# A change to a kernel

A Trainium2 kernel in raw Bass. Each change is traced through the code before it is run; then its result is given, and at the end why.

## The inputs

From the reference program:

~~~python
kernel_name = 'mk_sandwich_d1_jaxref_r4_185ccd'
_drawn_inputs = setup_inputs
def setup_inputs(seed: int=0):
    np.random.seed(seed)
    _w = jnp.asarray
    def _L0_attn_setup():
        import jax, jax.numpy as jnp
        import numpy as np
        EMBED = 1024
        HEADS = 16
        HEAD_DIM = EMBED // HEADS
        ROT = 64
        B, S = (1, 512)
        MASK_VAL = -1000000000.0
        def _rotate_every_two(x):
            r = jnp.stack((x[..., 1::2], x[..., ::2]), axis=-1)
            return r.reshape(x.shape)
        def _fixed_pos_embedding(seq_len, rot_dim):
            inv_freq = 1.0 / 10000.0 ** (jnp.arange(0, rot_dim, 2, dtype=jnp.float32) / rot_dim)
            t = jnp.arange(seq_len, dtype=jnp.float32)
            sinusoid = jnp.einsum('i,j->ij', t, inv_freq)
            return (jnp.sin(sinusoid), jnp.cos(sinusoid))
        def _apply_rotary(x, sin, cos):
            sin = jnp.repeat(sin[None, :, None, :], 2, axis=3)
            cos = jnp.repeat(cos[None, :, None, :], 2, axis=3)
            return x * cos + _rotate_every_two(x) * sin
        key = jax.random.key(seed)
        ks = jax.random.split(key, 5)
        sc = 0.02
        return {'hidden_states': jax.random.normal(ks[0], (B, S, EMBED), jnp.float32), 'Wq': jax.random.normal(ks[1], (EMBED, EMBED), jnp.float32) * sc, 'Wk': jax.random.normal(ks[2], (EMBED, EMBED), jnp.float32) * sc, 'Wv': jax.random.normal(ks[3], (EMBED, EMBED), jnp.float32) * sc, 'Wo': jax.random.normal(ks[4], (EMBED, EMBED), jnp.float32) * sc}
    _L0_attn_in = _L0_attn_setup()
    def _L0_ffn_setup():
        import jax, jax.numpy as jnp
        import numpy as np
        ALPHA = 32
        R = 16
        SCALING = ALPHA / R
        key = jax.random.key(seed)
        k1, k2, k3, k4 = jax.random.split(key, 4)
        B_, S, D = (4, 512, 1024)
        H, r, O = (8, R, 1024)
        x = jax.random.normal(k1, (B_, S, D), dtype=jnp.float32)
        A = jax.random.normal(k2, (H, r, D), dtype=jnp.float32) * 0.02
        Bm = jax.random.normal(k3, (H, O, r), dtype=jnp.float32) * 0.02
        Wr = jax.random.normal(k4, (H, D), dtype=jnp.float32) * 0.02
        br = jnp.zeros((H,), dtype=jnp.float32)
        return {'x': x, 'A': A, 'B': Bm, 'Wr': Wr, 'br': br}
    _L0_ffn_in = _L0_ffn_setup()
    _d = {'L0_attn_hidden_states': _L0_attn_in['hidden_states'], 'L0_attn_Wq': _L0_attn_in['Wq'], 'L0_attn_Wk': _L0_attn_in['Wk'], 'L0_attn_Wv': _L0_attn_in['Wv'], 'L0_attn_Wo': _L0_attn_in['Wo'], 'L0_ffn_A': _L0_ffn_in['A'], 'L0_ffn_B': _L0_ffn_in['B'], 'L0_ffn_Wr': _L0_ffn_in['Wr'], 'L0_ffn_br': _L0_ffn_in['br']}
    _x0 = _d['L0_attn_hidden_states']
    _d['L0_attn_hidden_states'] = jax.random.normal(jax.random.fold_in(jax.random.key(seed), 1), (4, 512, 1024), dtype=_x0.dtype)
    del _x0
    return _d
def setup_inputs(seed=0):
    import zlib
    import numpy as np
    out = dict(_drawn_inputs(seed))
    spreads = {'L0_ffn_br': (0.0, 0.1)}
    factors = {}
    for name, (base, spread) in spreads.items():
        noise = np.random.default_rng([zlib.crc32(name.encode()), seed]).standard_normal(out[name].shape)
        drawn = base * np.exp(spread * noise) if base else spread * noise
        out[name] = jnp.asarray(drawn.astype(out[name].dtype))
    for name, factor in factors.items():
        out[name] = (out[name] * factor).astype(out[name].dtype)
    return out
~~~

## The kernel

This version passes the check below. Parts that the changes do not touch are left out, as marked.

~~~python
from contextlib import ExitStack
import concourse.bass as bass
from concourse import mybir
F32 = mybir.dt.float32
F32R = mybir.dt.float32r
ALU = mybir.AluOpType
ACT = mybir.ActivationFunctionType
AX = mybir.AxisListType
P = 128
EMBED = 1024
SEQ = 512
BATCHES = 4
HEADS = 16
DH = EMBED // HEADS
TOKENS = BATCHES * SEQ
KC = EMBED // P
PAIRS = HEADS // 2
QT = SEQ // P
STEPS = 2 * QT
HALVES = 2
# ... lines 21 to 27 stand in the diff
HR = EXPERTS * RANK
# ... lines 29 to 42 left out
WO_AT = {STEPS * WO_EARLY + 4: 0} | {WO_SLOT + s: c for s, c in ((4, 1), (9, 2), (10, 3), (12, 4), (13, 5), (16, 6), (17, 7))}
WO_POOL_AT = {STEPS * WO_EARLY + 6: 0} | {WO_SLOT + s: c for s, c in ((6, 1), (9, 2), (10, 3), (13, 4), (16, 5), (17, 6), (18, 7))}
# ... lines 45 to 51 stand in the diff
        def sb(stack, name, shape, dt=F32):
            return stack.enter_context(nc.sbuf_tensor(name, shape, dt))
        def sem(name):
            return ctx.enter_context(nc.semaphore(name))
        bank = [ctx.enter_context(nc.psum_tensor(f"bank{i}", [P, 512], F32)) for i in range(8)]
        grp_ps = bank[0:2]
        sc_ps = bank[2:4]
        pt_ps = bank[4:6]
        o_ps = bank[6]
        tr_ps = bank[7]
# ... lines 62 to 65 left out
        sL.close()
        big_hi = sb(ctx, "big_hi", [P, 8192], F32R)
# ... lines 68 to 76 stand in the diff
        sA = ExitStack()
        xin = sb(sA, "xin", [P, 2, EMBED])
# ... lines 79 to 86 left out
        ident = sb(ctx, "ident", [P, P])
# ... lines 88 to 104 left out
        sB = ExitStack()
# ... lines 106 to 108 left out
        w_sum = sb(sB, "w_sum", [P, EMBED])
        rope = sb(sB, "rope", [P, SEQ])
# ... lines 111 to 125 stand in the diff
        hold_lo = xn[:, 1, :].rearrange("p (c t) -> p c t", c=KC)
# ... lines 127 to 135 stand in the diff
        br_sb = sb(sC, "br_sb", [P, ARW])
# ... lines 137 to 157 left out
        x1_shifted = sb(sC, "x1_shifted", [P, EMBED])
# ... lines 159 to 165 stand in the diff
        ln_stat = sem("ln_stat")
# ... lines 167 to 170 left out
        tr_done = sem("tr_done")
        tr_hi = sem("tr_hi")
        tr_lo = sem("tr_lo")
        v_hi_done = sem("v_hi_done")
# ... lines 175 to 184 stand in the diff
        qk_hi_done = sem("qk_hi_done")
# ... lines 186 to 195 left out
        pv_done = sem("pv_done")
        olow_done = sem("olow_done")
        osum_done = sem("osum_done")
# ... lines 199 to 247 left out
        def late(count, first):
            return not isinstance(count, int) or count >= first
        def real(u):
            return not isinstance(u, int) or 0 <= u < UNITS
        def trailing(u, s, lag):
            at = s - lag
            a, q = u - 1 + at // STEPS, at % STEPS
            return a, q, STEPS * a + q
        def x_fill(batch, c):
            return CHUNKS * batch + c
        def x_count(u, half, ahead):
# ... lines 259 to 266 stand in the diff
            return u == 1 if isinstance(u, int) and u < 2 else ahead and not (isinstance(u, int) and u == 2 * AHEAD + 1)
        def ahead_tile(u):
            return u + EARLY - 2
        def x_buffer(n):
            if not isinstance(n, int) or n >= EARLY:
                return xin[:, 0, :], x_in[0], 16 * (n - EARLY // 2 - 1)
            if n % 4 in (2, 3):
# ... lines 274 to 280 stand in the diff
                slot(0, 1, half)
# ... lines 282 to 317 left out
        def _(sp):
# ... lines 319 to 325 left out
            def hold_x(n, kept_before):
                sp.wait_ge(tr_lo, kept_before + 2)
                for kept, staged in zip(xT_hold, (hold_hi, hold_lo)):
# ... lines 329 to 346 stand in the diff
                    batch = 2 * half + b
                    sp.dma_start(scratch[2 * pair + h, :, batch * SEQ:(batch + 1) * SEQ],
                                 o_sum[:, h, :]).then_inc(o_out[h], 16)
            def load_wo(c):
                if c == 0:
# ... lines 352 to 360 stand in the diff
                    sp.wait_ge(oT_lo_done, t - 1)
# ... lines 362 to 371 left out
            load_w(0, 0, 0)
# ... lines 373 to 381 stand in the diff
                u = 2 * pair + b + UPH * half
                crossing = isinstance(pair, int) and pair == 0
                stored = (PAIRS - 1, half - 1) if crossing else (pair - 1, half)
# ... lines 385 to 390 stand in the diff
                    load_x(ahead_tile(u) + 1)
# ... lines 392 to 397 left out
                if isinstance(u, int) and u == UNITS - 2:
                    for h in range(2):
                        sp.wait_ge(w_sum_done[h], 2 * PAIRS)
                        sp.wait_ge(o_out[h], 16 * UPH)
                    load_oT(0, 0)
                    load_oT(1, 1)
# ... lines 404 to 411 stand in the diff
                        load_wo(c)
# ... lines 413 to 415 left out
                if isinstance(u, int) and u == UNITS + 1:
                    sp.wait_ge(s_done, STEPS * UNITS)
                    sp.wait_ge(neg_done, STEPS * UNITS)
                    sp.dma_start(ar_raw[:, :, :], ar).then_inc(ffn_in, 16)
# ... lines 420 to 427 stand in the diff
            run_slots(sp, slot)
            sp.wait_ge(pv_done, HEADS * BATCHES)
            for h in range(2):
                sp.wait_ge(o_out[h], 16 * UNITS)
            def turn(t, i):
                more = tiled(t + 2) and not (isinstance(t, int) and t >= TILES - 2)
# ... lines 434 to 458 left out
        def _(pool):
# ... lines 460 to 476 left out
            def w_pairs(m, n):
                pool.wait_ge(w_in[m], 16 * n + 16)
                if m == 1:
                    pool.wait_ge(w_lo_done[0], n + 1)
                elif late(n, 1):
                    pool.wait_ge(w_lo_done[1], n)
                even, odd = w_raw[:, m, 0:EMBED:2], w_raw[:, m, 1:EMBED:2]
                pool.tensor_tensor(w_sum[:, 0:EMBED:2], even, odd, ALU.add)
# ... lines 485 to 508 stand in the diff
                    if isinstance(u, int) and u == UNITS and s in (4, 5):
# ... lines 510 to 512 left out
                    if isinstance(u, int) and u == UNITS + 1 and s == 3:
                        pool.wait_ge(bt_hi_done, 1)
                        pool.tensor_tensor(bt_lo, bt_raw, bt_hi.bitcast(F32), ALU.subtract).then_inc(bt_lo_done, 1)
# ... lines 516 to 557 left out
        def _(act):
# ... lines 559 to 565 left out
            def x_normal(n):
                act.wait_ge(ln_dve, LN_STEPS * (n + 1))
                if isinstance(n, int) and 2 <= n < EARLY:
                    act.wait_ge(tr_done, x_fill((n - 2) // 4, 2 * ((n - 2) % 4) + 1) + 1)
                normal(xn[:, n % 2 if isinstance(n, int) and n < EARLY else 0, :], x_buffer(n)[0]).then_inc(normed, 1)
            def x_chunk(batch, c):
                act.wait_ge(tr_done, x_fill(batch, c) + 1)
# ... lines 573 to 591 stand in the diff
                    n = P * (q % QT + 1)
# ... lines 593 to 596 left out
            def pt_high(u, s):
                a, q, g = trailing(u, s, 3)
                if real(a):
# ... lines 600 to 603 left out
                    act.activation(pT_hi[:, h, 0:i + 1, P * i:P * i + P],
                                   pt_ps[q % 2][:, 0:P * (i + 1)].rearrange("p (j t) -> p j t", j=i + 1),
                                   ACT.Copy).then_inc(pt_hi_done, 1)
            def q_high(u, b):
                act.wait_ge(rot_done, 2 * u + 1)
                if late(u, 2):
                    act.wait_ge(s_done, STEPS * (u - 1))
                for h in range(2):
                    own = slice(DH * h, DH * h + DH)
                    act.activation(q_hl[own, b, h, :], rot[own, :], ACT.Copy).then_inc(qk_hi_done, 1)
            def k_high(u, b, h):
                own, other = slice(DH * h, DH * h + DH), slice(DH * (1 - h), DH * (1 - h) + DH)
# ... lines 616 to 636 stand in the diff
                ln_start(6)
# ... lines 638 to 644 left out
                k_high(0, 0, 1)
# ... lines 646 to 661 stand in the diff
                    if s == 1 and real(u - 2):
                        o_lower(u - 2, 0)
# ... lines 664 to 678 stand in the diff
                    if b == 1 and s == 4 and not (isinstance(u, int) and u >= UNITS - 1):
# ... lines 680 to 689 stand in the diff
                    if isinstance(u, int) and u == UNITS + 1:
# ... lines 691 to 694 left out
                        if s == 3:
                            act.wait_ge(ffn_in, 32)
                            act.activation(ar_hi, ar_raw[:, :, :], ACT.Copy).then_inc(ffn_hi_done, 1)
                            o_lower(u - 2, 1)
                        if s == 4:
# ... lines 700 to 706 stand in the diff
                act.activation(wo_hi[c], wo_raw[c], ACT.Copy).then_inc(wo_hi_done, 1)
            def oT_high(t, i, count):
                act.wait_ge(oT_in[i], count)
                if late(t, 2):
                    act.wait_ge(y_done, t - 1)
                act.activation(oT_hi[:, i, :, :], oT[:, i, :, :], ACT.Copy).then_inc(oT_hi_done, 1)
# ... lines 713 to 729 left out
            for c in range(4, CHUNKS):
# ... lines 731 to 739 stand in the diff
                act.wait_ge(x2t_done, 2 * t + k + 1)
                if late(t, 1) and k == 0:
                    act.wait_ge(low_done, t)
                act.activation(x2T_hi[:, 4 * k:4 * k + 4, :], x2_bank(t, k)[:, :].rearrange("p (c t) -> p c t", c=4),
                               ACT.Copy).then_inc(x2T_hi_done, 1)
            def shift(dst):
                return act.activation(dst, dst, ACT.Identity, bias=nmr_last[:, 0:1], scale=1.0)
            def mixture(t, i):
# ... lines 748 to 757 left out
                else:
                    first = normal(res[:, i, half(0)], e_bank(t, 0)[:, :])
# ... lines 760 to 816 left out
        def _(dve):
# ... lines 818 to 850 left out
            def x_chunk(batch, c):
                dve.wait_ge(tr_hi, x_fill(batch, c) + 1)
                at = (slice(None), batch % 2, slice(4 * (c % 2), 4 * (c % 2) + 4),
# ... lines 854 to 856 left out
            def hold_chunk(u, c, half, ahead):
# ... lines 858 to 860 left out
                at = (slice(None), slice(PART * c, PART * c + PART), slice(None))
# ... lines 862 to 887 left out
            def pt_low(u, s):
                a, q, g = trailing(u, s, 3)
                if real(a):
                    i, h = q % QT, q // QT
                    dve.wait_ge(pt_hi_done, g + 1)
                    at = (slice(None), h, slice(0, i + 1), slice(P * i, P * i + P))
                    dve.tensor_tensor(pT_lo[at], pt_ps[q % 2][:, 0:P * (i + 1)].rearrange("p (j t) -> p j t", j=i + 1),
# ... lines 895 to 905 stand in the diff
                dve.tensor_tensor(q_hl[other, b, h, :], rot[own, :], q_hl[own, b, h, :].bitcast(F32),
                                  ALU.subtract).then_inc(qk_lo_done, 1)
            def k_low(u, b, h):
                own = slice(DH * h, DH * h + DH)
# ... lines 910 to 926 stand in the diff
                rotate(0, 0, 0)
# ... lines 928 to 938 left out
            def slot(pair, b, half, ahead=False):
# ... lines 940 to 944 left out
                for s in range(STEPS):
# ... lines 946 to 951 stand in the diff
                        if s in (4, 5):
# ... lines 953 to 957 left out
                        pt_low(u, s)
# ... lines 959 to 966 stand in the diff
# ... lines 967 to 1049 left out
            x_half(6, 0)
# ... lines 1051 to 1057 stand in the diff
                dve.wait_ge((e0_done, e_done)[k], t + 1)
                half_stats(k, e_bank(t, k)[:, :])
            def e_scale(t, i):
# ... lines 1061 to 1065 left out
                dve.tensor_tensor(nmr[:, :], nm3[:, :], nm1[:, i:i + 1], ALU.add).then_inc(shifted, 1)
# ... lines 1067 to 1178 left out
            dve.scalar_tensor_tensor(out=res[:, 1, half(1)], in0=e_bank(last, 1)[:, :], scalar=rstd_last[:, 0:1],
                                     in1=x1_shifted[:, half(1)], op0=ALU.mult, op1=ALU.add).then_inc(last_sum, 1)
            dve.wait_ge(last_res, 1)
            dve.tensor_tensor(res[:, 1, half(0)], res[:, 1, half(0)], x1_shifted[:, half(0)], ALU.add).then_inc(last_add, 1)
        @block.tensor
        def _(pe):
            def products(dst, terms, first, last):
                for n, (lhsT, rhs) in enumerate(terms):
                    mm = pe.matmul(dst, lhsT, rhs, start=first and n == 0, stop=last and n == len(terms) - 1)
                return mm
# ... lines 1189 to 1195 stand in the diff
                for k in range(4):
                    col = P * (4 * (c % 2) + k)
                    last = pe.transpose(x_bank(batch, c)[:, P * k:P * k + P], xn[:, c // 2 % 2, col:col + P], ident[:, :])
                last.then_inc(tr_done, 1)
            def warm(count):
                for _ in range(count):
                    pe.matmul(grp_ps[1][:, :], q_hl[:, 0, 0, 0:P], q_hl[:, 0, 0, :], start=True, stop=True)
# ... lines 1203 to 1210 stand in the diff
                for k in range(PART):
# ... lines 1212 to 1253 stand in the diff
                    ab = (b + 1 + (s - 1) // STEPS) % 2
# ... lines 1255 to 1279 left out
            def attend(a, b, h):
                if real(a):
                    g = STEPS * a + QT * h + QT - 1
# ... lines 1283 to 1299 stand in the diff
                    if isinstance(t, int) and t == 0:
                        pe.wait_ge(rot_done, 2 * UNITS)
                    pe.wait_ge(oT_hi_done, t + 1)
                    pe.wait_ge(oT_lo_done, t + 1)
                    if isinstance(t, int) and t == 1:
# ... lines 1305 to 1312 stand in the diff
                    if isinstance(t, int) and t == 0 and k == 0:
                        pe.wait_ge(wo_hi_done, c + 1)
                        pe.wait_ge(wo_lo_done, c + 1)
                    cols = slice(512 * k, 512 * k + 512)
# ... lines 1317 to 1322 left out
                    last.then_inc(y0_done, 1)
# ... lines 1324 to 1341 stand in the diff
                        attend(u - 2, b, 1)
# ... lines 1343 to 1356 left out
            for n, count in enumerate((6, 7, 4, 0)):
# ... lines 1358 to 1370 stand in the diff
                elif not (final(t) and k == 1):
                    pe.wait_ge(x2T_hi_done, 2 * t + k)
                    pe.wait_ge(x2T_lo_done, 2 * t + k)
                src = x1_of(t, i)
# ... lines 1375 to 1398 left out
            def experts_half(t, k):
# ... lines 1400 to 1408 left out
                cols = slice(512 * k, 512 * k + 512)
# ... lines 1410 to 1482 left out
    wqkv = np.ascontiguousarray(np.stack([pair_blocks(w) for w in (L0_attn_Wq, L0_attn_Wk, L0_attn_Wv)]))
# ... lines 1484 to 1507 left out
~~~

## The check

Each version is built for the chip and then run in the instruction-level simulator with its race detector on. The run must end, and the outputs must be finite and agree with the reference within bounds. A version can fail by a data race, a semaphore race, a deadlock, NaN or inf, wrong values, a read of memory that it has not written, or a refusal by the build. The simulator fills memory that was never written with NaN and refuses most reads of bytes that still belong to an earlier tile.

## Change 1, to the kernel above

~~~diff
--- before.py
+++ after.py
@@ -21,7 +21,6 @@
 UNITS = PAIRS * BATCHES
 UPH = UNITS // HALVES
 GROUP_MM = 3 * KC
-MM_STEP = 3 * GROUP_MM // STEPS
 TILES = TOKENS // P
 EXPERTS = 8
 RANK = 16
@@ -45,7 +44,8 @@
 EARLY = TILES // 2
 AHEAD = EARLY // 2
 PART = KC // 2
-HOLD_AT = (4, 7)
+HOLD_AT = (1, 3)
+QUAD = 4
 X_BANKS = (4, 5, 6, 7, 2, 3)
 def sandwich_kernel(nc, x, wqkv, wo, ar, bt, br, cos, sin, scratch, out):
     with ExitStack() as ctx:
@@ -68,9 +68,14 @@
         big_lo = sb(ctx, "big_lo", [P, 8192], F32R)
         xT_hi = big_hi[:, :].rearrange("p (b c t) -> p b c t", b=2, c=KC)
         xT_lo = big_lo[:, :].rearrange("p (b c t) -> p b c t", b=2, c=KC)
-        w_raw = sb(ctx, "w_raw", [P, 3, EMBED])
-        w_hi = sb(ctx, "w_hi", [P, 3, EMBED], F32R)
-        w_lo = sb(ctx, "w_lo", [P, 3, EMBED], F32R)
+        w_raw = sb(ctx, "w_raw", [P, 2, EMBED])
+        w_hi = sb(ctx, "w_hi", [P, 2, EMBED], F32R)
+        w_lo = sb(ctx, "w_lo", [P, 2, EMBED], F32R)
+        wv_hi = sb(ctx, "wv_hi", [P, 2, EMBED], F32R)
+        sV = ExitStack()
+        wv_raw = sb(sV, "wv_raw", [P, 2, EMBED])
+        sV.close()
+        wv_lo = sb(ctx, "wv_lo", [P, 2, EMBED], F32R)
         oT_hi = w_hi[:, 0:2, :].rearrange("p i (c t) -> p i c t", c=KC)
         oT_lo = w_lo[:, 0:2, :].rearrange("p i (c t) -> p i c t", c=KC)
         xT_hold = [nc.dram_tensor(f"xT_hold_{n}", (P, KC, 2 * SEQ), F32, kind="Internal").ap() for n in ("hi", "lo")]
@@ -111,15 +116,17 @@
         rot = sb(sB, "rot", [P, SEQ])
         mask = sb(sB, "mask", [P, SEQ])
         v_hl = sb(sB, "v_hl", [P, 2, QT, 2, 2 * DH], F32R)
-        raw = sb(sB, "raw", [P, SEQ])
         sign = sb(sB, "sign", [P, 1])
         prob = sb(sB, "prob", [P, 4, SEQ])
-        pT_hi = sb(sB, "pT_hi", [P, 2, QT, SEQ], F32R)
-        pT_lo = sb(sB, "pT_lo", [P, 2, QT, SEQ], F32R)
+        sH = ExitStack()
+        holes = sb(sH, "holes", [P, 4, QT, SEQ])
+        sH.close()
+        pT = sb(sB, "pT", [P, 4, QT, SEQ], F32R)
+        pT_hi, pT_lo = pT[:, 0:2, :, :], pT[:, 2:4, :, :]
         nmax = sb(sB, "nmax", [P, 4])
         rsum = sb(sB, "rsum", [P, 4])
         rinv = sb(sB, "rinv", [P, 4])
-        o_low = sb(sB, "o_low", [DH, SEQ])
+        o_low = holes[0:DH, :, 1, 0:P]
         o_sum = sb(sB, "o_sum", [DH, 2, SEQ])
         low_masked = sb(sB, "low_masked", [P, P])
         hold_hi = xin[:, 1, :].rearrange("p (c t) -> p c t", c=KC)
@@ -127,9 +134,9 @@
         sB.close()
         sC = ExitStack()
         xres = land[:, EMBED * (KC - 2):EMBED * KC].rearrange("p (i n) -> p i n", i=2)
-        bt_raw = w_raw[:, 2, :]
-        bt_hi = w_hi[:, 2, :]
-        bt_lo = w_lo[:, 2, :]
+        bt_raw = wv_raw[:, 1, :]
+        bt_hi = wv_hi[:, 0, :]
+        bt_lo = wv_lo[:, 0, :]
         x1 = sb(sC, "x1", [P, 2, EMBED])
         x1_last = sb(sC, "x1_last", [P, EMBED])
         ar_raw = sb(sC, "ar_raw", [P, KC, ARW])
@@ -159,7 +166,11 @@
         sC.close()
         tables_in = sem("tables_in")
         x_in = [sem(f"x_in{i}") for i in range(4)]
-        w_in = [sem(f"w_in{m}") for m in range(3)]
+        w_in = [sem(f"w_in{m}") for m in range(2)]
+        wv_in = [sem(f"wv_in{p}") for p in range(2)]
+        wv_hi_done = sem("wv_hi_done")
+        wv_lo_done = sem("wv_lo_done")
+        v_sum_done = sem("v_sum_done")
         consts = sem("consts")
         eps_set = sem("eps_set")
         k_zeroed = sem("k_zeroed")
@@ -175,10 +186,9 @@
         v_lo_done = sem("v_lo_done")
         held = sem("held")
         xT_in = [sem(f"xT_in{i}") for i in range(4)]
-        w_hi_done = [sem(f"w_hi_done{m}") for m in range(3)]
-        w_lo_done = [sem(f"w_lo_done{m}") for m in range(3)]
+        w_hi_done = [sem(f"w_hi_done{m}") for m in range(2)]
+        w_lo_done = [sem(f"w_lo_done{m}") for m in range(2)]
         grp_done = sem("grp_done")
-        v_read = sem("v_read")
         w_sum_done = [sem(f"w_sum_done{m}") for m in range(2)]
         rope_set = sem("rope_set")
         rot_done = sem("rot_done")
@@ -259,8 +269,31 @@
             if ahead:
                 return 2 * CHUNKS + 2 * (u - 2)
             return 2 * CHUNKS if half == 0 and isinstance(u, int) and u < 2 else 4 * CHUNKS
-        def v_fill(u, half, ahead):
-            return u - 1 + x_count(u, half, ahead)
+        def v_job(m):
+            return m // QUAD, m % QUAD // 2, 2 * (m % 2)
+        def v_bank(m):
+            return o_ps if m == 0 else tr_ps
+        def v_summed_in(u):
+            return [0, 1] if u == 0 else [u + 1] if u < UNITS - 1 else []
+        def v_read_in(u):
+            return [0, 1] if u == 1 else [u] if 2 <= u < UNITS else []
+        def v_pair(m, p, lo):
+            g, b, j = v_job(m)
+            d = slice(DH * lo, DH * lo + DH)
+            if p == 0:
+                return v_hl[:, b, j:j + 2, :, d]
+            if b == 0 and j == 0 and g % 2:
+                return pT[:, :, 3, 2 * P:3 * P].rearrange("p (t h) d -> p t h d", t=2)[:, :, :, d]
+            return pT[:, j:j + 2, 3 if b else 2, 0:2 * P].rearrange("p t (h d) -> p t h d", h=2)[:, :, :, d]
+        def v_sums(m, p):
+            return v_bank(m)[:, :].rearrange("p (t q h d) -> p t q h d", t=2, q=2, h=2)[:, :, p, :, :]
+        def v_tile(a, j, h):
+            g, p, b = a // QUAD, a % QUAD // 2, a % 2
+            if p == 0:
+                return v_hl[:, b, j, h, :]
+            if b == 0 and j < 2 and g % 2:
+                return pT[:, 2 * j + h, 3, 2 * P:3 * P]
+            return pT[:, j, 3 if b else 2, P * h:P * h + P]
         def x_chunks(u, s):
             return ([], [0, 1], [], [2, 3], [4, 5], [6, 7], [], [])[s] if isinstance(u, int) and u == 0 else []
         def prepares(u, ahead):
@@ -274,7 +307,7 @@
                 return prob[:, 2 * (n % 4) - 4:2 * (n % 4) - 2, :].rearrange("p a b -> p (a b)"), x_in[n % 4], 16 * (n // 4) + 16
             return xin[:, n % 4, :], x_in[n % 4], 16 * (n // 4) + 16
         def x_bank(batch, c):
-            return bank[X_BANKS[x_fill(batch, c) % len(X_BANKS)]]
+            return bank[X_BANKS[c % len(X_BANKS)] if batch == 0 else 2 + c % 4]
         def run_slots(eng, slot):
             for half in range(HALVES):
                 slot(0, 0, half)
@@ -329,18 +362,20 @@
                     sp.dma_start(kept[:, :, bass.ds((n - EARLY) * P, P)], staged).then_inc(held, 16)
             def load_xT(b):
                 sp.wait_ge(held, 32 * EARLY + 32)
-                sp.wait_ge(grp_done, 3 * (UPH - 2 + b) + 3)
+                sp.wait_ge(grp_done, 2 * (UPH - 2 + b) + 2)
+                sp.wait_ge(v_sum_done, UPH - 2 + 2 * b)
                 for i in range(2):
                     for kept, xT in zip(xT_hold, (xT_hi, xT_lo)):
                         sp.dma_start(xT[:, b, PART * i:PART * i + PART, :].bitcast(F32), kept[:, PART * i:PART * i + PART, SEQ * b:SEQ * b + SEQ]
                                      ).then_inc(xT_in[2 * b + i], 16)
             def load_w(m, n, pair):
-                if late(n, 1) and m < 2:
+                if late(n, 1):
                     sp.wait_ge(w_sum_done[m], n)
-                elif late(n, 1):
-                    sp.wait_ge(w_hi_done[m], n)
-                    sp.wait_ge(w_lo_done[m], n)
                 sp.dma_start(w_raw[:, m, :], wqkv[m, pair, :, :]).then_inc(w_in[m], 16)
+            def load_wv(g, p):
+                if g > 0:
+                    sp.wait_ge(v_sum_done, QUAD * g)
+                sp.dma_start(wv_raw[:, p, :], wqkv[2, (2 * g + p) % PAIRS, :, :]).then_inc(wv_in[p], 16)
             def store_o(u, pair, b, half, h):
                 if real(u):
                     sp.wait_ge(osum_done, 2 * u + h + 1)
@@ -352,9 +387,11 @@
                     sp.wait_ge(held, 32 * EARLY + 32)
                     sp.wait_ge(normed, TILES)
                 elif c == 2:
-                    sp.wait_ge(grp_done, 3 * (UNITS - 1))
+                    sp.wait_ge(grp_done, 2 * (UNITS - 1))
+                    sp.wait_ge(v_sum_done, UNITS - 2)
                 elif c == 6:
-                    sp.wait_ge(grp_done, 3 * UNITS)
+                    sp.wait_ge(grp_done, 2 * UNITS)
+                    sp.wait_ge(v_sum_done, UNITS)
                 sp.dma_start(wo_raw[c], wo[c * P:(c + 1) * P, :]).then_inc(wo_in[c], 16)
             def load_oT(t, i):
                 if late(t, 2):
@@ -373,9 +410,10 @@
             load_x(2)
             load_x(3)
             sp.dma_start(rope[:, :], cos).then_inc(tables_in, 16)
-            sp.dma_start(raw[:, :], sin).then_inc(tables_in, 16)
+            sp.dma_start(rot[:, :], sin).then_inc(tables_in, 16)
             load_w(1, 0, 0)
-            load_w(2, 0, 0)
+            load_wv(0, 0)
+            load_wv(0, 1)
             for n in range(4, EARLY):
                 load_x(n)
             def slot(pair, b, half, ahead=False):
@@ -385,6 +423,9 @@
                 more = b == 0 and not (isinstance(u, int) and u >= UNITS - 2)
                 n = pair + PAIRS * half + 1
                 nxt = (pair + 1) % PAIRS if isinstance(pair, int) else pair + 1
+                if u % QUAD == QUAD - 1 and u < UNITS - 1:
+                    load_wv(u // QUAD + 1, 0)
+                    load_wv(u // QUAD + 1, 1)
                 if isinstance(u, int) and u in (UPH - 1, UPH):
                     load_xT(u - UPH + 1)
                 if prepares(u, ahead):
@@ -404,8 +445,7 @@
                 if isinstance(u, int) and u == UNITS - 1:
                     for c in range(2, 6):
                         load_wo(c)
-                    sp.wait_ge(w_hi_done[2], 2 * PAIRS)
-                    sp.wait_ge(w_lo_done[2], 2 * PAIRS)
+                    sp.wait_ge(v_sum_done, UNITS)
                     sp.dma_start(bt_raw, bt).then_inc(bt_in, 16)
                 if isinstance(u, int) and u == UNITS:
                     for c in range(6, KC):
@@ -420,8 +460,6 @@
                     sp.dma_start(br_sb[:, HR:ARW], br).then_inc(ffn_in, 16)
                     load_oT(3, 1)
                 store_o(u - 2, stored[0], b, stored[1], 0)
-                if more:
-                    load_w(2, n, nxt)
                 store_o(u - 2, stored[0], b, stored[1], 1)
                 if ahead:
                     hold_x(ahead_tile(u), x_count(u, half, ahead))
@@ -485,24 +523,28 @@
                 pool.tensor_tensor(w_sum[:, 1:EMBED:2], even, odd, ALU.subtract).then_inc(w_sum_done[m], 1)
             def w_low(m, n):
                 pool.wait_ge(w_hi_done[m], n + 1)
-                src = w_sum[:, :] if m < 2 else w_raw[:, m, :]
-                pool.tensor_tensor(w_lo[:, m, :], src, w_hi[:, m, :].bitcast(F32), ALU.subtract
+                pool.tensor_tensor(w_lo[:, m, :], w_sum[:, :], w_hi[:, m, :].bitcast(F32), ALU.subtract
                                    ).then_inc(w_lo_done[m], 1)
+            def wv_low(g, p):
+                pool.wait_ge(wv_hi_done, 2 * g + p + 1)
+                pool.tensor_tensor(wv_lo[:, p, :], wv_raw[:, p, :], wv_hi[:, p, :].bitcast(F32), ALU.subtract
+                                   ).then_inc(wv_lo_done, 1)
             for m in range(2):
                 w_pairs(m, 0)
                 w_low(m, 0)
-            w_low(2, 0)
+            wv_low(0, 0)
+            wv_low(0, 1)
             def slot(pair, b, half, ahead=False):
                 u = 2 * pair + b + UPH * half
                 n = pair + PAIRS * half
                 for s in range(STEPS):
                     divide(u, s)
-                    if s == 1 and b == 0 and real(u) and late(n, 1):
-                        w_low(2, n)
+                    if u % QUAD == QUAD - 1 and u < UNITS - 1 and s in (3, 4):
+                        wv_low(u // QUAD + 1, s - 3)
                     if b == 1 and not (isinstance(u, int) and u >= UNITS - 1):
-                        if s in (2, 5):
-                            w_pairs(s // 5, n + 1)
-                        if s in (4, 7):
+                        if s in (1, 6):
+                            w_pairs(s // 6, n + 1)
+                        if s in (5, 7):
                             w_low(s // 7, n + 1)
                     if isinstance(u, int) and STEPS * u + s == STEPS * UNITS - 5:
                         oT_low(0, 0)
@@ -573,19 +615,19 @@
                 dst = xT_hi[:, batch % 2, 4 * (c % 2):4 * (c % 2) + 4, P * (c // 2):P * (c // 2) + P]
                 act.activation(dst, x_bank(batch, c)[:, :].rearrange("p (c t) -> p c t", c=4), ACT.Copy).then_inc(tr_hi, 1)
             def hold_chunk(u, c, fill):
-                act.wait_ge(tr_done, fill + c + 2)
+                act.wait_ge(tr_done, fill + c + 1)
                 if c == 0:
                     act.wait_ge(held, 32 * (u - 1))
                 act.activation(hold_hi[:, PART * c:PART * c + PART, :].bitcast(F32R),
                                tr_ps[:, :].rearrange("p (c t) -> p c t", c=PART), ACT.Copy).then_inc(tr_hi, 1)
             def w_high(m, n):
-                if m < 2:
-                    act.wait_ge(w_sum_done[m], n + 1)
-                else:
-                    act.wait_ge(w_in[m], 16 * n + 16)
+                act.wait_ge(w_sum_done[m], n + 1)
                 if late(n, 1):
-                    act.wait_ge(grp_done, 6 * n - 2 + m)
-                act.activation(w_hi[:, m, :], w_sum[:, :] if m < 2 else w_raw[:, m, :], ACT.Copy).then_inc(w_hi_done[m], 1)
+                    act.wait_ge(grp_done, 4 * n - 1 + m)
+                act.activation(w_hi[:, m, :], w_sum[:, :], ACT.Copy).then_inc(w_hi_done[m], 1)
+            def wv_high(g, p):
+                act.wait_ge(wv_in[p], 16 * g + 16)
+                act.activation(wv_hi[:, p, :], wv_raw[:, p, :], ACT.Copy).then_inc(wv_hi_done, 1)
             def exponent(u, s):
                 a, q, g = trailing(u, s, 1)
                 if real(a):
@@ -616,21 +658,17 @@
                 act.wait_ge(rot_done, 2 * u + 2)
                 act.activation(k_hh[other, b, h, :], rot[own, :], ACT.Copy)
                 act.activation(k_hh[own, b, h, :], rot[own, :], ACT.Copy).then_inc(qk_hi_done, 1)
-            def v_raw(u, b):
-                act.wait_ge(grp_done, 3 * u + 3)
-                act.activation(raw[:, :], grp_ps[b][:, :], ACT.Copy).then_inc(v_read, 1)
-            def v_high(u, b, fill):
-                act.wait_ge(tr_done, fill + 1)
-                if late(u, 2):
-                    act.wait_ge(pv_done, 2 * (u - 1))
-                act.activation(v_hl[:, b, :, :, 0:DH].rearrange("p j h d -> p (j h) d"),
-                               tr_ps[:, :].rearrange("p (j d) -> p j d", d=DH), ACT.Copy).then_inc(v_hi_done, 1)
+            def v_high(m, p):
+                act.wait_ge(v_sum_done, m + 1)
+                if m > 2:
+                    act.wait_ge(pv_done, 2 * (m - 2))
+                act.activation(v_pair(m, p, 0), v_sums(m, p), ACT.Copy).then_inc(v_hi_done, 1)
             def o_lower(a, h):
                 n = 2 * a + h
                 act.wait_ge(pv_done, n + 1)
                 if late(n, 1):
                     act.wait_ge(osum_done, n)
-                act.activation(o_low[:, :], o_ps[DH:2 * DH, :], ACT.Copy).then_inc(olow_done, 1)
+                act.activation(o_low, o_ps[DH:2 * DH, :].rearrange("p (a n) -> p a n", a=4), ACT.Copy).then_inc(olow_done, 1)
             def first_slot():
                 x_chunk(1, 0)
                 x_chunk(1, 1)
@@ -646,16 +684,16 @@
             def slot(pair, b, half, ahead=False):
                 u = 2 * pair + b + UPH * half
                 n = pair + PAIRS * half
-                fill = v_fill(u, half, ahead)
+                fill = x_count(u, half, ahead)
                 if isinstance(u, int) and u == 0:
                     first_slot()
                     return
                 for s in range(STEPS):
+                    if s == 0:
+                        for m in v_read_in(u):
+                            v_high(m, 0)
+                            v_high(m, 1)
                     exponent(u, s)
-                    if s == 0 and real(u - 1):
-                        v_raw(u - 1, 1 - b)
-                    if s == 2 and real(u - 1):
-                        v_high(u - 1, 1 - b, fill)
                     if prepares(u, ahead) and s == 6:
                         ln_start(ahead_tile(u) + 1)
                     pt_high(u, s)
@@ -664,15 +702,15 @@
                     if s == 5 and real(u - 2) and not (isinstance(u, int) and u > UNITS):
                         o_lower(u - 2, 1)
                     if real(u):
-                        if s == 0 and b == 0 and late(n, 1):
-                            w_high(2, n)
+                        if u % QUAD == QUAD - 1 and u < UNITS - 1 and s in (2, 3):
+                            wv_high(u // QUAD + 1, s - 2)
                         if s == 3:
                             q_high(u, b)
                         if s == 6:
                             k_high(u, b, 0)
                             k_high(u, b, 1)
                         if b == 1 and not (isinstance(u, int) and u == UNITS - 1):
-                            if s == 6:
+                            if s == 7:
                                 w_high(1, n + 1)
                     if ahead and s in HOLD_AT:
                         hold_chunk(u, HOLD_AT.index(s), fill)
@@ -680,10 +718,10 @@
                         w_high(0, n + 1)
                     if prepares(u, ahead) and s == 7:
                         if ahead:
-                            act.wait_ge(tr_done, fill + 3)
+                            act.wait_ge(tr_done, fill + 2)
                         x_normal(ahead_tile(u) + 1)
                     if isinstance(u, int) and u == UNITS - 1 and s in (3, 6):
-                        act.wait_ge(grp_done, 3 * u + s // 3)
+                        act.wait_ge(grp_done, 2 * u + s // 3)
                         oT_high(s // 6, s // 6, 16)
                     if isinstance(u, int) and STEPS * u + s in WO_AT:
                         wo_high(WO_AT[STEPS * u + s])
@@ -700,7 +738,7 @@
                             ln_start(ln_second(0))
                     if isinstance(u, int) and u == UNITS and s == 5:
                         act.wait_ge(bt_in, 16)
-                        act.wait_ge(grp_done, 3 * UNITS)
+                        act.wait_ge(v_sum_done, UNITS)
                         act.activation(bt_hi, bt_raw, ACT.Copy).then_inc(bt_hi_done, 1)
             def wo_high(c):
                 act.wait_ge(wo_in[c], 16)
@@ -731,9 +769,10 @@
                 x_chunk(0, c)
             w_high(1, 0)
             ln_start(4)
-            w_high(2, 0)
+            wv_high(0, 0)
             x_normal(4)
             ln_start(5)
+            wv_high(0, 1)
             x_normal(5)
             run_slots(act, slot)
             def x2T_high(t, k):
@@ -895,11 +934,11 @@
                                       pT_hi[at].bitcast(F32), ALU.subtract).then_inc(pt_lo_done, 1)
             def rotate(u, b, k):
                 m = 2 * u + k
-                dve.wait_ge(grp_done, 3 * u + k + 1)
+                dve.wait_ge(grp_done, 2 * u + k + 1)
                 if late(m, 1):
                     dve.wait_ge(qk_hi_done, 4 * u + 2 * k)
                     dve.wait_ge(qk_lo_done, 4 * u + 2 * k)
-                dve.tensor_tensor(rot[:, :], grp_ps[(b + k) % 2][:, :], rope[:, :], ALU.mult).then_inc(rot_done, 1)
+                dve.tensor_tensor(rot[:, :], grp_ps[k][:, :], rope[:, :], ALU.mult).then_inc(rot_done, 1)
             def q_low(u, b, h):
                 own, other = slice(DH * h, DH * h + DH), slice(DH * (1 - h), DH * (1 - h) + DH)
                 dve.wait_ge(qk_hi_done, 4 * u + 1 + h)
@@ -910,17 +949,16 @@
                 dve.wait_ge(qk_hi_done, 4 * u + 3 + h)
                 dve.tensor_tensor(k_lo[own, b, h, :], rot[own, :], k_hh[own, b, h, :].bitcast(F32), ALU.subtract
                                   ).then_inc(qk_lo_done, 1)
-            def v_low(u, b):
-                dve.wait_ge(v_hi_done, u + 1)
-                dve.tensor_tensor(v_hl[:, b, :, :, DH:2 * DH].rearrange("p j h d -> p (j h) d"),
-                                  tr_ps[:, :].rearrange("p (j d) -> p j d", d=DH),
-                                  v_hl[:, b, :, :, 0:DH].rearrange("p j h d -> p (j h) d").bitcast(F32),
-                                  ALU.subtract).then_inc(v_lo_done, 1)
+            def v_low(m, p):
+                dve.wait_ge(v_hi_done, 2 * m + 2)
+                dve.tensor_tensor(v_pair(m, p, 1), v_sums(m, p), v_pair(m, p, 0).bitcast(F32), ALU.subtract
+                                  ).then_inc(v_lo_done, 1)
             def o_add(a, h):
                 dve.wait_ge(olow_done, 2 * a + h + 1)
                 if late(a, 1):
                     dve.wait_ge(o_out[h], 16 * a)
-                dve.tensor_tensor(o_sum[:, h, :], o_ps[0:DH, :], o_low[:, :], ALU.add).then_inc(osum_done, 1)
+                dve.tensor_tensor(o_sum[:, h, :].rearrange("p (a n) -> p a n", a=4),
+                                  o_ps[0:DH, :].rearrange("p (a n) -> p a n", a=4), o_low, ALU.add).then_inc(osum_done, 1)
             def first_slot():
                 x_half(6, 1)
                 ln_variance(6)
@@ -946,6 +984,10 @@
                     negate(u, s)
                     if not closing or (u == UNITS and s == 0):
                         pt_low(u, s - 1)
+                    if s == 0:
+                        for m in v_read_in(u):
+                            v_low(m, 0)
+                            v_low(m, 1)
                     if s == 0 and real(u - 1):
                         k_low(u - 1, 1 - b, 1)
                     if real(u):
@@ -959,8 +1001,6 @@
                     if real(u):
                         if s in (3, 6):
                             rotate(u, b, s // 6)
-                    if s == 2 and real(u - 1):
-                        v_low(u - 1, 1 - b)
                     if s == 1 and real(u - 2):
                         o_add(u - 2, 0)
                     if s == 6 and real(u - 2) and not (closing and u > UNITS):
@@ -1051,7 +1091,7 @@
             x_scale(5)
             dve.wait_ge(tables_in, 32)
             dve.wait_ge(rope_set, 2)
-            dve.scalar_tensor_tensor(out=rope[:, :], in0=raw[:, :], scalar=sign[:, 0:1], in1=rope[:, :],
+            dve.scalar_tensor_tensor(out=rope[:, :], in0=rot[:, :], scalar=sign[:, 0:1], in1=rope[:, :],
                                      op0=ALU.mult, op1=ALU.add).then_inc(rope_set, 1)
             run_slots(dve, slot)
             def e_stats(t, k):
@@ -1189,7 +1229,7 @@
             def x_chunk(batch, c):
                 f = x_fill(batch, c)
                 pe.wait_ge(normed, 4 * batch + c // 2 + 1)
-                reads = f + 1 - len(X_BANKS)
+                reads = f + 1 - (len(X_BANKS) if batch == 0 else 4)
                 if reads > 0:
                     pe.wait_ge(tr_hi, reads)
                     pe.wait_ge(tr_lo, reads)
@@ -1203,8 +1243,8 @@
             def hold_chunk(u, c, half, ahead):
                 pe.wait_ge(normed, ahead_tile(u) + 1)
                 if c == 0:
-                    pe.wait_ge(v_hi_done, u)
-                    pe.wait_ge(v_lo_done, u)
+                    pe.wait_ge(v_hi_done, 2 * u + 2)
+                    pe.wait_ge(v_lo_done, 2 * u + 2)
                 else:
                     pe.wait_ge(tr_hi, x_count(u, half, ahead) + 1)
                     pe.wait_ge(tr_lo, x_count(u, half, ahead) + 1)
@@ -1212,42 +1252,54 @@
                     col = P * (PART * c + k)
                     last = pe.transpose(tr_ps[:, P * k:P * k + P], xn[:, 0, col:col + P], ident[:, :])
                 last.then_inc(tr_done, 1)
-            def v_turn(u, turned):
-                pe.wait_ge(v_read, u + 1)
-                pe.wait_ge(tr_hi, turned)
-                pe.wait_ge(tr_lo, turned)
-                if late(u, 1):
-                    pe.wait_ge(v_hi_done, u)
-                    pe.wait_ge(v_lo_done, u)
-                for k in range(QT):
-                    last = pe.transpose(tr_ps[:, P * k:P * k + P], raw[:, P * k:P * k + P], ident[:, :])
-                last.then_inc(tr_done, 1)
-            def project(u, b, n, half, first, count, early=False):
+            def project(u, b, n, first, count, early=False):
                 for mm in range(first, first + count):
                     k, at = mm // GROUP_MM, mm % GROUP_MM
                     c, part = at // 3, at % 3
                     if at == 0:
                         pe.wait_ge(w_hi_done[k], n + 1)
                         pe.wait_ge(w_lo_done[k], n + 1)
-                        if k == 1 and late(u, 1):
-                            pe.wait_ge(v_read, u)
-                        elif k == 2 or late(u, 1):
-                            pe.wait_ge(rot_done, 2 * u + k // 2)
-                        if isinstance(u, int) and u == 0 and k == 0 and early:
+                        if u > 0:
+                            pe.wait_ge(rot_done, 2 * u - 1 + k)
+                        if u == 0 and k == 0 and early:
                             pe.wait_ge(tr_hi, PART)
                             pe.wait_ge(tr_lo, PART)
-                        elif isinstance(u, int) and u in (0, 1) and k == 0:
+                        elif u in (0, 1) and k == 0:
                             pe.wait_ge(tr_hi, x_fill(b, CHUNKS - 1) + 1)
                             pe.wait_ge(tr_lo, x_fill(b, CHUNKS - 1) + 1)
-                    if isinstance(u, int) and u in (UPH, UPH + 1) and k == 0 and part == 0 and c % PART == 0:
+                    if u == UPH + 1 and k == 0 and part == 0 and c % PART == 0:
                         pe.wait_ge(xT_in[2 * b + c // PART], 32)
                     w = (w_lo if part == 2 else w_hi)[:, k, P * c:P * c + P]
                     xt = (xT_lo if part == 1 else xT_hi)[:, b, c, :]
-                    halved = isinstance(u, int) and u == 0 and k == 0
+                    halved = u == 0 and k == 0
                     cols = slice(0 if not halved or early else SEQ // 2, SEQ // 2 if early else SEQ)
-                    done = pe.matmul(grp_ps[(b + k) % 2][:, cols], w, xt[:, cols], start=at == 0, stop=at == GROUP_MM - 1)
+                    done = pe.matmul(grp_ps[k][:, cols], w, xt[:, cols], start=at == 0, stop=at == GROUP_MM - 1)
                     if at == GROUP_MM - 1 and not early:
                         done.then_inc(grp_done, 1)
+            def v_project(m, kept, first, count):
+                g, b, j0 = v_job(m)
+                for mm in range(2 * first, 2 * (first + count)):
+                    t, at = mm // GROUP_MM, mm % GROUP_MM
+                    c, part = (at // 2, at % 2) if at < 2 * KC else (at - 2 * KC, 2)
+                    if mm == 0:
+                        pe.wait_ge(wv_hi_done, 2 * g + 2)
+                        if m > 1:
+                            pe.wait_ge(v_hi_done, 2 * m)
+                            pe.wait_ge(v_lo_done, 2 * m)
+                        if kept:
+                            pe.wait_ge(tr_hi, kept)
+                            pe.wait_ge(tr_lo, kept)
+                    if mm == 2 * KC:
+                        pe.wait_ge(wv_lo_done, 2 * g + 2)
+                    if m == UPH and t == 0 and part == 0 and c % PART == 0:
+                        pe.wait_ge(xT_in[c // PART], 32)
+                    tile = slice(P * (j0 + t), P * (j0 + t) + P)
+                    x_t = (xT_lo if part == 1 else xT_hi)[:, b, c, tile]
+                    w = (wv_lo if part == 2 else wv_hi)[:, :, P * c:P * c + P]
+                    done = pe.matmul(v_bank(m)[:, 2 * P * t:2 * P * t + 2 * P].rearrange("p (a n) -> p a n", a=2), x_t, w,
+                                     start=at == 0, stop=at == GROUP_MM - 1)
+                if first + count == GROUP_MM:
+                    done.then_inc(v_sum_done, 1)
             def scores(u, s, b):
                 a, q, g = trailing(u, s, 1)
                 if real(a):
@@ -1283,17 +1335,18 @@
                     pe.wait_ge(pt_hi_done, g + 1)
                     pe.wait_ge(pt_lo_done, g + 1)
                     if h == 0:
-                        pe.wait_ge(v_hi_done, a + 1)
-                        pe.wait_ge(v_lo_done, a + 1)
+                        m = QUAD * (a // QUAD) + 2 * (a % 2) + 1
+                        pe.wait_ge(v_hi_done, 2 * m + 1 + a % QUAD // 2)
+                        pe.wait_ge(v_lo_done, 2 * m + 1 + a % QUAD // 2)
                     if late(2 * a + h, 1):
                         pe.wait_ge(osum_done, 2 * a + h)
                     for j in (0, 1, 3, 2):
                         cols = slice(P * j, SEQ)
                         if j != 2:
-                            pe.matmul(o_ps[:, cols], v_hl[:, b, j, h, :], pT_hi[:, h, j, cols], start=j == 0, stop=False)
-                        pe.matmul(o_ps[0:DH, cols], v_hl[:, b, j, h, 0:DH], pT_lo[:, h, j, cols], start=False, stop=False)
+                            pe.matmul(o_ps[:, cols], v_tile(a, j, h), pT_hi[:, h, j, cols], start=j == 0, stop=False)
+                        pe.matmul(o_ps[0:DH, cols], v_tile(a, j, h)[:, 0:DH], pT_lo[:, h, j, cols], start=False, stop=False)
                         if j == 2:
-                            last = pe.matmul(o_ps[:, cols], v_hl[:, b, j, h, :], pT_hi[:, h, j, cols], start=False, stop=True)
+                            last = pe.matmul(o_ps[:, cols], v_tile(a, j, h), pT_hi[:, h, j, cols], start=False, stop=True)
                     last.then_inc(pv_done, 1)
             def y_half(t, i, k, c0, c1):
                 if k == 0 and c0 == 0 and c1 > c0:
@@ -1305,8 +1358,6 @@
                         pe.wait_ge(neg_done, STEPS * UNITS - 1)
                     if late(t, 2):
                         pe.wait_ge(x1_done, t - 1)
-                if isinstance(t, int) and t == 0 and k == 1 and c0 == 0:
-                    pe.wait_ge(v_read, UNITS)
                 if isinstance(t, int) and t == 1 and k == 1 and c0 == 0:
                     pe.wait_ge(neg_done, STEPS * UNITS)
                 for c in range(c0, c1):
@@ -1324,18 +1375,23 @@
             def slot(pair, b, half, ahead=False):
                 u = 2 * pair + b + UPH * half
                 n = pair + PAIRS * half
+                total = GROUP_MM * (2 + len(v_summed_in(u)))
+                third = 4 if u == 0 else 3
+                kept = x_count(u, half, ahead) + 2 if ahead else 0
+                def project_next(first, count):
+                    if real(u):
+                        for at in range(first, min(first + count, total)):
+                            if at < 2 * GROUP_MM:
+                                project(u, b, n, at, 1)
+                            else:
+                                v_project(v_summed_in(u)[at // GROUP_MM - 2], kept, at % GROUP_MM, 1)
                 for s in range(STEPS):
-                    third = MM_STEP // 3
-                    def project_third(k):
-                        if real(u):
-                            project(u, b, n, half, MM_STEP * s + third * k, third)
-                    project_third(0)
-                    if s == 2 and real(u - 1):
-                        v_turn(u - 1, x_count(u, half, ahead))
+                    per = 8 if u == UNITS - 1 else 3 * third
+                    project_next(per * s, third)
                     scores(u, s, b)
-                    project_third(1)
+                    project_next(per * s + third, third)
                     turn_probs(u, s)
-                    project_third(2)
+                    project_next(per * s + 2 * third, per - 2 * third)
                     if s == 0:
                         attend(u - 2, b, 0)
                     if s == (3 if isinstance(u, int) and u == UNITS + 1 else 4):
@@ -1358,13 +1414,13 @@
                 x_chunk(0, 2 * n)
                 x_chunk(0, 2 * n + 1)
                 warm(count)
-            project(0, 0, 0, 0, 0, GROUP_MM, True)
+            project(0, 0, 0, 0, GROUP_MM, True)
             run_slots(pe, slot)
             def x2_turn(t, i, k):
                 pe.wait_ge((x1_half, x1_done)[k], t + 1)
                 if isinstance(t, int) and t == 0 and k == 0:
-                    pe.wait_ge(v_hi_done, UNITS)
-                    pe.wait_ge(v_lo_done, UNITS)
+                    pe.wait_ge(v_hi_done, 2 * UNITS)
+                    pe.wait_ge(v_lo_done, 2 * UNITS)
                 elif isinstance(t, int) and t == 0:
                     pe.wait_ge(pt_hi_done, STEPS * UNITS)
                     pe.wait_ge(pt_lo_done, STEPS * UNITS)
~~~

### Trace

1. The diff, in order.
 - Constants: `MM_STEP` goes, `HOLD_AT` becomes (1, 3), `QUAD` = 4.
 - SBUF: `w_raw/w_hi/w_lo` shrink to two matrices. `wv_hi` is new, and `wv_raw` is closed before `wv_lo` is allocated. `raw` and the old `o_low` go. `holes` is closed before `pT`. The `bt_*` views move to the wv buffers.
 - Semaphores: `wv_in`, `wv_hi_done`, `wv_lo_done`, `v_sum_done` in; `v_read` out.
 - Index helpers `v_job` to `v_tile`; `x_bank` uses banks 2-5 for batch 1.
 - SP: `load_wv`, `load_xT`, `load_wo`, sin into `rot`, the wait for `bt`. Pool: `wv_low`, shifted steps. ACT: `v_high`, `wv_high`, `o_lower`. DVE: `v_low`, `rotate`, `o_add`.
 - PE: `project`, `v_project`, `attend`, slot pacing. `grp_done` now counts 2 per unit, `v_hi_done` and `v_lo_done` 2 per job.

2. Job map. UNITS = 32. Job m has g = m//4, b = m%4//2, key tiles j and j+1, and both pairs p of the group. Jobs 0 and 1 are summed in slot 0, job u+1 in slot u up to 30 (job 31). Reads: jobs 0 and 1 in slot 1, job u in slot u. That gives 32 jobs and 64 `v_hi_done`, equal to the `2 * UNITS` in `x2_turn`.

3. Arithmetic of `v_project`. 48 matmuls, 24 per t: 16 alternate `xT_hi`/`xT_lo` against `wv_hi`, 8 take `xT_hi` with `wv_lo`. lhsT is [128, 128 tokens], the moving operand [128, 2, 128], the output 256 columns. Does the `start` of t = 1 spoil t = 0 in the same bank? The Trainium skill's PSUM page says first_mm clears bits, not data, and t = 0 has finished by then. `v_sums` splits 512 as (t q h d), token-major like the old transposed result. Values agree.

4. PE pacing. Slot 0: total 96, third 4, per 12, 8 × 12 = 96. A middle slot: 72 = 8 × 9. Slot 31: total 48, per 8, chunks 3+3+2, finished at s = 5. The k = 0 group ends at s = 2 and k = 1 at s = 5, before the rotates at 3 and 6. In `wait_ge(rot_done, 2 * u - 1 + k)`, u = 5, k = 0 gives 9, the q rotate of unit 4, which read `grp_ps[0]`; k = 1 gives 10, which read bank 1. The removed `v_read` waits of `project` and `y_half` guarded `grp_ps` reads that no longer exist. For `y_half`, `rot_done` at 2 * UNITS covers both banks.

5. Banks of the early transposes. Batch 0 uses 4,5,6,7,2,3,4,5. Batch 1 uses 2,3,4,5,2,3,4,5. Fill 8 waits for reads = 5, so fill 4 (bank 2) is drained; fill 11 waits for 8, fill 7 (bank 5); fill 12 waits for 9, fill 8. Job 0 writes bank 6 and job 1 bank 7 in slot 0, after `project(0)` waited for 8 reads. Scores first touch banks 2 and 3 in slot 1, after `project(1)` waited for 16. No conflict.

6. Does `attend(0)` overwrite job 0's sums in `o_ps`? It waits for `v_hi_done` and `v_lo_done` at 2*1+1 = 3; job 0's four reads are counted by 2. For unit 5, m = 7 and it waits for 15, which slot 7's reads give at s = 0; PE attends unit 5 in slot 7. ACT's `v_high(7)` needs `v_sum_done` 8 (slot 6) and `pv_done` 10 (units 0-4, the last in slot 6). No cycle.

7. `tr_ps` is shared by jobs and hold chunks. In slot 2 the job 2 reads end at count 6, and `hold_chunk` waits for 2*2+2 = 6 on both. Job 3 starts at mm 48, in s = 5, with kept = 16+2 = 18. ACT's hold reads wait for `tr_done` 17 and 18, right without the old V transpose. The PE call of `hold_chunk` is not printed; if it follows `HOLD_AT` it precedes s = 5. `v_low` waits for 2m+2, so both ACT reads of that bank are over.

8. Are the pT holes free? Probabilities use key tile j only at columns from 128j. `o_low` takes j = 1, 0:128; b = 0 takes j = 2, 0:256; b = 1 takes j = 3, 0:256; the odd-g b = 0 first job takes j = 3, 256:384. All lie below the diagonal, disjoint. `attend` reads columns from 128j only.

9. Reuse of V. Job 8 (g = 2) waits for `pv_done` 12, units 0-5. Unit 6 still needs group 1's pair 1, held at j = 3, 256:384, while job 8 writes j = 2 of planes 0-1, last used by unit 2. Job 9 waits for 14, units through 6, and overwrites planes 2-3, which unit 6 read. Job 10 waits for 16, so unit 7 is done. For p = 0, job 8 overwrites what unit 4 read last. `v_tile` uses the same `g % 2` test and planes as `v_pair`.

10. Are `wv_raw` and `wv_lo` the same bytes? `sV.close()` before `wv_lo` suggests so, and `wv_low` then works in place, elementwise. `wv_high` reads first, by `wv_hi_done`. `load_wv(1, p)` waits for `v_sum_done` 4, after group 0's last matmul; the overwrites of `wv_hi` and `wv_lo` follow from that DMA. PE asks for 2g+2 of each. Slot 3: ACT at s = 2, 3, Pool at 3, 4, PE at s = 5. `bt_raw` is plane 1 and `bt_lo` plane 0, and both follow `v_sum_done` 32, reached in slot 30.

11. xT reload. `load_xT(0)` waits for `grp_done` 30 (unit 14) and `v_sum_done` 14; the last b = 0 jobs are 12 and 13. Job 16, in slot 15, waits for `xT_in[0]` and `xT_in[1]`, which also serves unit 16 on the same engine. `load_xT(1)` waits for 32 and 16; jobs 14 and 15 are the last of b = 1. Unit 17 waits chunk by chunk, and job 18 follows it. `load_wo`: 62 and 30 cover unit 30 and jobs 28 and 29; 64 and 32 cover the rest.

12. Pool's moved steps: `w_pairs` at 1 and 6, `w_low` at 5 and 7, ACT `w_high(1)` at 7. `w_pairs(1)` needs `w_lo_done[0]` from s = 5. `w_high` waits for 4n-1+m: n = 1 gives 3 and 4, unit 1's groups. `w_high(0)` runs at s = 4 of the b = 1 slots.

13. `hold_chunk` at s = 1 needs `held` 32*(u-1), including the previous slot's store. SP issues that after the `o_add` at s = 6 of the previous slot, so it is earlier work. `x_normal` waits for fill+2, the second hold transpose.

14. sin lands in `rot`, and `tables_in` 32 precedes its read. DVE overwrites `rot` later, in `rotate(0, 0, 0)`, after `ln_variance(6)` has waited for `ln_stat` 20, which DVE's own `x_half(6, 1)` raises behind that read.

15. Space. The wv buffers add 16 KiB and the `w_*` cuts save 12; `raw` and `o_low` save 4. The attention phase is level, while the expert phase grows 4 KiB; its total cannot be formed. Its tensors also overlay slightly moved sB tensors; the first, `x1` and `x1_last`, lie before the removed `raw`. The later ones are partly unprinted.

16. Are slot numbers always Python integers, as `u % QUAD` inside an `if` demands? `run_slots` is partly omitted. Unit-specific tests over the whole range, `WO_AT` among them, are consistent with full unrolling.

17. No fault is found. The riskiest new access is pair 1's V inside `pT`, closed by the `g % 2` branch together with `pv_done, 2 * (m - 2)`. The remaining risk is the hidden overlays and the unseen PE hold step. The forecast is a pass.

Verdict before the run: it passes the check (chance of passing: 82 in 100).

### Result

The version passed the check. It also gave the right result on a Trainium2 chip.

## Why change 1 passed

A near version failed with a data race:

~~~text
PsumBankConflict: PSUM bank conflict (core 0): DVE READ(bank6) and the earlier Activation READ(bank6) both use PSUM bank 6, partitions 0-31, and nothing orders them: the earlier instruction is Activation instruction #53 and engine DVE is only synchronized with Activation instructions through #52.
Prior Instruction I-1658 : ACT Activation wait:S[v_sum_done]>=1 out=[dt.float32r@pT_set+1024:[[8192, 128], [2048, 2], [128, 2], [1, 64]]] in=[dt.float32@bank6_set+128:[[512, 128], [256, 2], [1, 128]], 0, 1, 0] func=ActivationFunctionType.Copy  update:S[v_hi_done]++1
[cut]
~~~

From that version to this one:

~~~diff
--- before.py
+++ after.py
@@ -951,5 +951,5 @@
                                   ).then_inc(qk_lo_done, 1)
             def v_low(m, p):
-                dve.wait_ge(v_hi_done, 2 * m + p + 1)
+                dve.wait_ge(v_hi_done, 2 * m + 2)
                 dve.tensor_tensor(v_pair(m, p, 1), v_sums(m, p), v_pair(m, p, 0).bitcast(F32), ALU.subtract
                                   ).then_inc(v_lo_done, 1)
~~~

The easiest place to break is the drain of a V job. One bank, `o_ps` for job 0 and `tr_ps` after it, is read four times: `v_high(m, 0)` and `v_high(m, 1)` on ACT, then `v_low(m, 0)` and `v_low(m, 1)` on DVE. Both ACT reads add one to `v_hi_done`. `dve.wait_ge(v_hi_done, 2 * m + 2)` therefore holds DVE until both are complete.

The near version waited for `2 * m + p + 1`, which is 1 for m = 0, p = 0. That is enough for the values, since the p = 0 high half is written, but not for the bank. The message names ACT's read of `bank6` at offset 128, gated by `v_sum_done` >= 1 and writing `pT` at offset 1024. That is `v_high(0, 1)`, with offset 1024 being key tile 2. DVE was synchronized only through instruction #52, with this read at #53. The DVE side is not printed in full, but is very likely `v_low(0, 0)`.

The deciding rule stands in both the message and the Trainium skill's PSUM page: two engines may not access one bank and quadrant at once, reads against reads included. The page reports wrong data and an error on the chip. The near version's chip run is not shown.

The trace in hindsight. Step 7 decided it: "`v_low` waits for 2m+2, so both ACT reads of that bank are over". It stated this for `tr_ps`; the near version failed on job 0 in `o_ps`, where the same line gives 2, and step 6 covered only the later overwrite by `attend`.

Step 4 is too broad: "The k = 0 group ends at s = 2 and k = 1 at s = 5". In slot 0, at 12 matmuls per step, they end at s = 1 and s = 3. Its conclusion, that both precede the rotates, stands.

Steps 7, 15 and 16 rested partly on left-out lines: PE's `hold_chunk` call, the overlays and `run_slots`. The pass on simulator and chip settles that they cause no failure here.

To carry over. When one PSUM bank's drain is split into several reads on two engines, check that the second engine's first read waits for the first engine's last read of that bank, not merely for the value it subtracts.
